# A change to a kernel

A Trainium2 kernel in raw Bass. Each change is traced through the code before it is run; then its result is given, and at the end why.

## The inputs

The reference program's inputs, by name, type and shape:

~~~text
x: float32 [1024, 512]
src: int32 [17408]
dst: int32 [17408]
L0_gnn_weight: float32 [512, 512]
L0_gnn_bias: float32 [512]
L0_ffn_gate_w: float32 [512, 16]
L0_ffn_gate_b: float32 [16]
L0_ffn_w1: float32 [16, 512, 1024]
L0_ffn_b1: float32 [16, 1024]
L0_ffn_w2: float32 [16, 1024, 512]
L0_ffn_b2: float32 [16, 512]
L0_ffn_gamma: float32 [16, 512]
L0_ffn_beta: float32 [16, 512]
L1_gnn_gate_W: float32 [512, 4]
L1_gnn_gate_b: float32 [4]
L1_gnn_Wl: float32 [4, 2, 512, 512]
L1_gnn_bl: float32 [4, 2, 512]
L1_gnn_Wr: float32 [4, 2, 512, 512]
L1_ffn_controller: float32 [512, 16, 4]
L1_ffn_f1: float32 [512, 16, 4, 32]
L1_ffn_f2: float32 [16, 4, 32, 512]
~~~

## The kernel

This version passes the check below. Parts that the changes do not touch are left out, as marked.

~~~python
from contextlib import ExitStack
import concourse.bass as bass
import concourse.mybir as mybir
P = 128
ALU = mybir.AluOpType
ACT = mybir.ActivationFunctionType
AX = mybir.AxisListType
F32 = mybir.dt.float32
F16 = mybir.dt.float16
FR = mybir.dt.float32r
I32 = mybir.dt.int32
N, D = 1024, 512
TT, DC = N // P, D // P
LN_EPS = 1e-5
class Chain:
    def __init__(self, sem):
        self.eng, self.sem, self.n = None, sem, 0
    def on(self, eng):
        self.eng = eng
        return self
    def __call__(self, ins):
        self.n += 1
        ins.then_inc(self.sem, 1)
        self.eng.wait_ge(self.sem, self.n)
class Kit:
    def __init__(self, nc, ctx):
        self.nc = nc
        self.semaphores = set()
        self.dve_chain = Chain(self.sem(ctx, "dve_own"))
        self.pool_chain = Chain(self.sem(ctx, "pool_own"))
    def sb(self, ctx, name, shape, dt=F32):
        return ctx.enter_context(self.nc.sbuf_tensor(name, shape, dt))
    def ps(self, ctx, name, shape, dt=F32):
        return ctx.enter_context(self.nc.psum_tensor(name, shape, dt))
    def sem(self, ctx, name):
        handle = ctx.enter_context(self.nc.semaphore(name))
        assert handle.num not in self.semaphores
        self.semaphores.add(handle.num)
        return handle
def rsqrt_steps(dve, step, out, var, eps, half, tmp):
    step(dve.tensor_scalar(half, var, eps, None, ALU.add))
    dve.tensor_scalar(tmp.bitcast(I32), half.bitcast(I32), 1, None, ALU.logical_shift_right)
    step(dve.tensor_scalar(half, half, -0.5, None, ALU.mult))
    step(dve.tensor_scalar(out.bitcast(I32), tmp.bitcast(I32), -1.0, float(0x5F3759DF), ALU.mult, ALU.add))
    for _ in range(3):
        if len(out.shape) == 2 and out.shape[1] == 1:
            step(dve.tensor_scalar(tmp, out, out, half, ALU.mult, ALU.mult))
        else:
            step(dve.tensor_tensor(tmp, out, out, ALU.mult))
            step(dve.tensor_tensor(tmp, tmp, half, ALU.mult))
        step(dve.scalar_tensor_tensor(out, tmp, 1.5, out, ALU.add, ALU.mult))
def row_stats(dve, st, t):
    return dve.bn_stats(st.stats[:, t, :], st.x[:, t, :])
def norm_stats(dve, step, st):
    for t in range(TT):
        ins = dve.bn_aggr(st.mv[:, t, :], st.stats[:, t, :])
    step(ins)
    step(dve.tensor_copy(st.var[:, :], st.mv[:, :, 1]))
    rsqrt_steps(dve, step, st.rstd[:, :], st.var[:, :], LN_EPS, st.half[:, :], st.tmp[:, :])
def norm_tile(dve, st, xn, t):
    return dve.tensor_scalar(xn[:, t, :], st.x[:, t, :], st.mv[:, t, 0:1], st.rstd[:, t:t + 1],
                             ALU.subtract, ALU.mult)
def product(pe, ps, left, right, n, start, stop, **kw):
    terms = [(a, b, i) for i in range(n) for a, b in ((0, 0), (0, 1), (1, 0))]
    for u, (a, b, i) in enumerate(terms):
        ins = pe.matmul(ps, left(a, i), right(b, i), start=start and u == 0, stop=stop and u == len(terms) - 1, **kw)
    return ins
E = 17408
EC = E // P
G = 5
ECP = EC + 2 * G
WD = 64
NW = N // WD
WN = WD * TT
CODE = 8
LB = 8
VISITS = 2 * G
GROUPS = -(-EC // G)
EXTRA = (GROUPS - 2) * NW
COUNT_MAX = 4095
class Persistent:
    def __init__(self, kit, ctx, graph_ctx):
# ... lines 83 to 95 left out
        self.rest_dram = kit.nc.dram_tensor("rest_dram", (P, TT, N), F32, kind="Internal").ap()
def turn_tile(pe, ps, st, t, xn_ready, xnT_ready, xnT_turned):
    pe.wait_ge(xn_ready, t + 1)
    if t >= 2:
        pe.wait_ge(xnT_ready, t - 1)
    for c in range(DC):
        ins = pe.transpose(ps[:, t % 2, c * P:(c + 1) * P], st.xn[:, t, c * P:(c + 1) * P], st.ident[:, :])
    ins.then_inc(xnT_turned, 1)
def take_tile(act, ps, st, t, xnT_ready, xnT_turned):
    act.wait_ge(xnT_turned, t + 1)
    act.activation(st.xnT[:, :, t * P:(t + 1) * P], ps[:, t % 2, :].rearrange("p (c m) -> p c m", m=P), ACT.Copy
                   ).then_inc(xnT_ready, 1)
def stage_graph(kit, st, x, src, dst, weight, bias):
    nc = kit.nc
    with ExitStack() as ctx:
# ... lines 111 to 182 left out
        with nc.Block() as block:
# ... lines 184 to 220 left out
            def _(dve):
# ... lines 222 to 294 left out
                with dve.Fori(0, extras) as i:
                    chunk = dve.value_load(extra_c[0:1, bass.ds(i, 1)], min_val=0, max_val=EC)
                    w = dve.value_load(extra_w[0:1, bass.ds(i, 1)], min_val=0, max_val=NW - 1)
                    for k in range(G):
                        dve.wait_ge(slots_free, i * G + (k + 1))
                        dve.tensor_scalar(hot_code[:, k, :], iota_16[:, :], ends[:, 1, bass.ds(chunk + k, 1)],
                                          shift[:, bass.ds(w, 1)], ALU.subtract, ALU.is_equal).then_inc(slots_full, 1)
                    dve.wait_ge(slots_free, i * G + 2 * G)
                    dve.tensor_tensor(exact[:, :, bass.ds(w * WD, WD)], exact[:, :, bass.ds(w * WD, WD)],
                                      ps_c[:, 0, :].rearrange("p (d h) -> p h d", h=TT), ALU.add
                                      ).then_inc(extra_taken, 1)
                def take_window(w):
                    dve.wait_ge(slots_free, extras * G + (w * VISITS + VISITS + G))
                    dve.tensor_tensor(exact[:, :, w * WD:(w + 1) * WD], exact[:, :, w * WD:(w + 1) * WD],
                                      ps_c[:, w % 2, :].rearrange("p (d h) -> p h d", h=TT), ALU.add
                                      ).then_inc(window_taken, 1)
                for w in range(NW):
# ... lines 312 to 314 left out
                    for i in range(VISITS):
                        dve.wait_ge(slots_free, extras * G + (w * VISITS + i + 1))
                        dve.tensor_scalar(hot_code[:, i % G, :], iota_16[:, :], ends[:, 1, bass.ds(first + i, 1)],
                                          float(-WN * w), ALU.subtract, ALU.is_equal).then_inc(slots_full, 1)
                    if w >= 1:
                        take_window(w - 1)
# ... lines 321 to 330 left out
                rsqrt_steps(dve, step, dinv[:, :], deg[:, :], 1.0, st.half[:, :], st.tmp[:, :])
                dve.nop().then_inc(dinv_ready, 1)
                dve.wait_ge(h_ready, TT)
                for t in range(TT):
# ... lines 335 to 356 left out
                with dve.If(dve.value_load(st.many[0:1, 0:1], min_val=0, max_val=1)):
                    for i in range(2 * TT):
# ... lines 359 to 362 left out
                        dve.tensor_tensor(rest[:, i % 2, :], exact[:, s, half], st.countT[:, s, half].bitcast(F32),
                                          ALU.subtract).then_inc(rest_ready, 1)
            @block.tensor
            def _(pe):
# ... lines 367 to 381 left out
                def weigh(m, c):
                    pe.wait_ge(xnT_ready, m + 1)
                    ins = pe.matmul(ps_m[:, m % 4, :], st.xnT[:, c, m * P:(m + 1) * P], wgt[:, c, :],
                                    start=c == 0, stop=c == DC - 1)
                    if c == DC - 1:
                        ins.then_inc(h_done, 1)
                def turn_count(t):
                    for half in range(2):
                        if t >= 1:
                            pe.wait_ge(turned_taken, t)
                        else:
                            pe.wait_ge(xnT_ready, TT)
                        for j in range(4):
                            ins = pe.transpose(ps_t[:, half, j * P:(j + 1) * P],
                                               exact[:, 4 * half + j, t * P:(t + 1) * P], st.ident[:, :])
                        ins.then_inc(turned, 1)
                pe.nop().then_inc(slots_free, G)
                pe.wait_ge(w_in, 32)
                pe.wait_ge(consts, 2)
                pe.wait_ge(table_ready, 1)
                def low_hot(chunk, i):
                    return hot_lo[:, bass.ds(chunk + i, 1), :].rearrange("p o m -> p (o m)")
                extras = pe.value_load(most[0:1, 0:1], min_val=1, max_val=EXTRA)
                low = pe.value_load(most[0:1, 1:2], min_val=1, max_val=EC // LB)
                pe.nop().then_inc(extra_taken, 1)
                with pe.Fori(0, extras) as i:
                    chunk = pe.value_load(extra_c[0:1, bass.ds(i, 1)], min_val=0, max_val=EC)
# ... lines 409 to 458 left out
                def low_hots(k):
                    for i in range(LB):
                        c = k * LB + i
                        ins = act.activation(away[:, k % 2, i, :], iota_16[:, 0:P], ACT.Abs, bias=ends[:, 0, c:c + 1])
                    ins.then_inc(away_ready, 1)
                    act.wait_ge(away_ready, k + 1)
                    act.activation(hot_lo[:, k * LB:(k + 1) * LB, :], away[:, k % 2, :, :], ACT.Relu,
                                   bias=1.0, scale=-1.0).then_inc(lo_ready, 1)
# ... lines 467 to 473 left out
                def take_h(m):
                    act.wait_ge(h_done, m + 1)
                    act.activation(h[:, m, :], ps_m[:, m % 4, :], ACT.Copy).then_inc(h_ready, 1)
                def take_sign(t):
                    for half in range(2):
                        act.wait_ge(turned, 2 * t + half + 1)
                        ins = act.activation(sign[:, t, half * 512:(half + 1) * 512], ps_t[:, half, :], ACT.Sign)
                    ins.then_inc(sign_ready, 1)
                    for half in range(2):
                        ins = act.activation(ps_t[:, half, :], ps_t[:, half, :], ACT.Copy,
                                             accum_out=deg_half[:, half, t:t + 1])
                    ins.then_inc(turned_taken, 1)
# ... lines 486 to 501 left out
EX, F, TOPK = 16, 1024, 2
FC = F // P
MAXT = N * TOPK // P + EX - 1
LISTS = 32
STEPS = 11
W2Q = 4
class LoopChain:
    def __init__(self, eng, sem, start):
        self.eng, self.sem, self.start, self.n = eng, sem, start, 0
    def __call__(self, ins):
        self.n += 1
        ins.then_inc(self.sem, 1)
        self.eng.wait_ge(self.sem, self.start + self.n)
def stage_moe(kit, st, gate_w, gate_b, w1, b1, w2, b2, gamma, beta):
    nc = kit.nc
    xn_dram = nc.dram_tensor("xn_dram", (N, D), F32, kind="Internal").ap()
    y_dram = nc.dram_tensor("y_dram", ((MAXT + 2) * P, D), F32, kind="Internal").ap()
    with ExitStack() as outer:
# ... lines 520 to 534 left out
        def load_w1(sp, e, b):
            sp.dma_start(w1_sb[:, b, :, :], w1[bass.ds(e, 1)].rearrange("e (c p) f -> p (e c) f", p=P)
                         ).then_inc(w1_in[b], 16)
            for i, v in enumerate((b2, gamma, beta)):
                sp.dma_start(affine[:, b, i, :], v[bass.ds(e, 1)].rearrange("e d -> (e d)").partition_broadcast(P)
                             ).then_inc(affine_in[b], 16)
        def load_w2(sp, e):
            sp.dma_start(w2_sb[:, :, :], w2[bass.ds(e, 1)].rearrange("e (f p) d -> p (e f) d", p=P)
                         ).then_inc(w2_in, 16)
        with ExitStack() as ctx:
# ... lines 545 to 555 left out
            before = sb("before", [P, P])
            score = sb("score", [P, TT, EX])
            best = sb("best", [P, TT, 8])
            which = sb("which", [P, TT, 8], mybir.dt.uint32)
# ... lines 560 to 591 left out
            with nc.Block() as block:
# ... lines 593 to 608 left out
                def _(pool):
                    step = kit.pool_chain.on(pool)
                    pool.iota(iota_i[:, :], pattern=[[1, P]], base=0, channel_multiplier=0)
                    pool.iota(node_i[:, :], pattern=[[P, TT]], base=0, channel_multiplier=1)
                    step(pool.memset(before[:, :], 1.0))
                    pool.affine_select(out=before[:, :], in_=before[:, :], compare_op=ALU.is_ge, fill=0.0,
                                       base=-1, pattern=[[1, P]], channel_multiplier=-1).then_inc(consts, 1)
                    pool.wait_ge(xn_stored, 16)
                    pool.wait_ge(listed_ready, 1)
                    pool.indirect_dma_start(out=rows[:, :], out_offset=None, in_=xn_dram,
                                            in_offset=bass.IndirectOffsetOnAxis(ap=rowlist[:, 0:1], axis=0)
                                            ).then_inc(rows_in, 16)
                @block.vector
                def _(dve):
                    step = kit.dve_chain.on(dve)
                    norm_stats(dve, step, st)
                    for t in range(TT):
# ... lines 626 to 637 left out
                    for t in range(TT):
                        dve.max_index(which[:, t, :], best[:, t, :], score[:, t, :])
                    dve.tensor_tensor(gap[:, :], best[:, :, 1], best[:, :, 0], ALU.subtract).then_inc(gap_ready, 1)
                    dve.wait_ge(gap_ready, 1)
                    step(dve.tensor_copy(which_f[:, :, :], which[:, :, 0:TOPK]))
# ... lines 643 to 665 left out
                    step(dve.tensor_tensor_scan(upto[:, :], st.ones[:, 0:EX], tiles[:, :], 0.0, ALU.mult, ALU.add))
                    step(dve.tensor_tensor(start[:, :], upto[:, :], tiles[:, :], ALU.subtract))
                    dve.tensor_copy(table[0:1, 0, :], tiles[0:1, :])
                    dve.tensor_copy(table[0:1, 1, :], start[0:1, :])
# ... lines 670 to 724 left out
                def _(act):
                    for t in range(TT):
                        take_tile(act, ps_t, st, t, xnT_ready, xnT_turned)
                    for q in range(2):
                        act.wait_ge(scored_T, q + 1)
                        act.activation(scoreT[:, q * 512:(q + 1) * 512], ps_q[:, q, :], ACT.Copy
                                       ).then_inc(scoreT_ready, 1)
                    act.wait_ge(gap_ready, 1)
                    act.activation(ratio[:, :], gap[:, :], ACT.Exp).then_inc(ratio_ready, 1)
        with ExitStack() as ctx:
# ... lines 735 to 741 left out
            y = sb("y", [P, D])
            y_norm = sb("y_norm", [P, D])
            y_out = sb("y_out", [P, D])
            zeros = sb("zeros", [P, D])
            stat = sb("stat", [P, 6])
            mean = sb("mean", [P, 2])
            rs = sb("rs", [P, 3])
            ps_x = kit.ps(ctx, "ps_x", [P, DC, P])
            ps_h = kit.ps(ctx, "ps_h", [P, FC, P])
# ... lines 751 to 755 left out
            y_done, y_taken = sem("y_done"), sem("y_taken")
            y_normed, y_scaled = sem("y_normed"), sem("y_scaled")
            y_ready, y_stored = sem("y_ready"), sem("y_stored")
            own = sem("own3")
            zeros_ready, zeros_stored = sem("zeros_ready"), sem("zeros_stored")
            def expert(eng, pair, b, of_first=None):
                e = pair * 2 + b
                if of_first is None:
                    before = eng.value_load(table[0:1, 1, bass.ds(e, 1)], min_val=0, max_val=MAXT - 1)
                else:
                    before = (of_first[2] + of_first[1]).with_bounds(min_val=0, max_val=MAXT - 1)
                tiles = eng.value_load(table[0:1, 0, bass.ds(e, 1)], min_val=1, max_val=TT)
                return e, tiles, before
            with nc.Block() as block:
                @block.sync
                def _(sp):
                    sp.wait_ge(w2_ready, W2Q)
                    load_w2(sp, 1)
                    with sp.Fori(0, EX // 2 - 1) as pair:
                        this = None
                        for b in range(2):
                            this = e, tiles, before = expert(sp, pair, b, this)
                            sp.wait_ge(w2_ready, (e + 2) * W2Q)
                            load_w2(sp, e + 2)
                            sp.wait_ge(y_ready, before + tiles + 1)
                            load_w1(sp, e + 2, b)
                    _, n, before = expert(sp, EX // 2 - 1, 1)
                    sp.wait_ge(zeros_ready, 1)
                    with sp.Fori(0, before * -1 - n + (MAXT + 1)) as i:
                        tile = (before + n + 1 + i).with_bounds(min_val=0, max_val=MAXT + 1)
                        sp.dma_start(y_dram[bass.ds(tile * P, P), :], zeros[:, :]).then_inc(zeros_stored, 16)
                        sp.wait_ge(zeros_stored, (i + 1) * 16)
                @block.gpsimd
                def _(pool):
                    def gather():
                        pool.indirect_dma_start(out=rows[:, :], out_offset=None, in_=xn_dram,
                                                in_offset=bass.IndirectOffsetOnAxis(ap=index[:, :], axis=0)
                                                ).then_inc(rows_in, 16)
                    def gather_and_scale(g, pair, b):
                        pool.wait_ge(rows_turned, g + 2)
                        following = (g + 2).with_bounds(min_val=0, max_val=LISTS + 1)
                        pool.tensor_copy(index[:, :], rowlist[:, bass.ds(following, 1)]).then_inc(index_ready, 1)
                        pool.wait_ge(index_ready, 1)
                        pool.wait_ge(index_ready, g + 2)
                        gather()
                        pool.wait_ge(affine_in[b], (pair + 1) * 48)
                        pool.wait_ge(y_normed, g + 1)
                        pool.wait_ge(y_stored, (g + 1) * 16)
                        pool.tensor_tensor(y_out[:, :], y_norm[:, :], affine[:, b, 1, :], ALU.mult
                                           ).then_inc(y_scaled, 1)
                        pool.wait_ge(y_scaled, g + 1)
                        pool.tensor_tensor(y_out[:, :], y_out[:, :], affine[:, b, 2, :], ALU.add
                                           ).then_inc(y_ready, 1)
                        pool.wait_ge(y_ready, g + 2)
                    pool.wait_ge(rows_turned, 1)
                    pool.tensor_copy(index[:, :], rowlist[:, 1:2]).then_inc(index_ready, 1)
                    pool.wait_ge(index_ready, 1)
                    gather()
                    pool.memset(y_out[:, :], 0.0).then_inc(y_ready, 1)
                    with pool.Fori(0, EX // 2) as pair:
                        this = None
                        for b in range(2):
                            this = _, tiles, before = expert(pool, pair, b, this)
                            with pool.Fori(0, tiles) as j:
                                gather_and_scale(before + j, pair, b)
                    last = pool.value_load(table[0:1, 1, EX - 1:EX], min_val=0, max_val=MAXT - 1)
                    n = pool.value_load(table[0:1, 0, EX - 1:EX], min_val=1, max_val=TT)
                    pool.wait_ge(rows_in, (last + n + 2) * 16)
                    pool.tensor_tensor(y_norm[:, 0:1], affine[:, 1, 1, 0:1], affine[:, 1, 1, 0:1], ALU.mult)
                @block.tensor
                def _(pe):
                    def turn(g):
                        pe.wait_ge(rows_in, (g + 1) * 16)
                        for c in range(DC):
                            ins = pe.transpose(ps_x[:, c, :], rows[:, c * P:(c + 1) * P], st.ident[:, :])
                        ins.then_inc(rows_turned, 1)
                    turn(0)
                    with pe.Fori(0, EX // 2) as pair:
                        this = None
                        for b in range(2):
                            this = _, tiles, before = expert(pe, pair, b, this)
                            with pe.Fori(0, tiles) as j:
                                g = before + j
                                pe.wait_ge(w1_in[b], (pair + 1) * 16)
                                pe.wait_ge(rowsT_ready, g + 1)
                                for f in range(FC):
                                    if f % 4 == 0:
                                        pe.wait_ge(h_taken, (g + 1) * 2 + (f // 4 - 1))
                                    for c in range(DC):
                                        ins = pe.matmul(ps_h[:, f, :], w1_sb[:, b, c, f * P:(f + 1) * P],
# ... lines 846 to 858 left out
                def _(act):
                    def take_rows(g):
                        act.wait_ge(rows_turned, g + 1)
                        act.activation(rowsT[:, :, :], ps_x[:, :, :], ACT.Copy).then_inc(rowsT_ready, 1)
                    def store(g):
                        act.wait_ge(y_ready, g + 1)
                        act.dma_start(y_dram[bass.ds(g * P, P), :], y_out[:, :]).then_inc(y_stored, 16)
                    def split_w2(number, b):
                        act.wait_ge(w2_in, number * 16)
                        for i in range(W2Q):
                            part = slice(i * FC // W2Q, (i + 1) * FC // W2Q)
                            act.activation(w2_hl[:, b, 0, part, :], w2_sb[:, part, :], ACT.Copy).then_inc(w2_high, 1)
                    act.nop().then_inc(h_taken, 2)
                    take_rows(0)
                    split_w2(1, 0)
                    with act.Fori(0, EX // 2) as pair:
                        this = None
                        for b in range(2):
                            this = e, tiles, before = expert(act, pair, b, this)
                            with act.Fori(0, tiles) as j:
                                g = (before + j).with_bounds(min_val=0, max_val=MAXT - 1)
                                for f in range(FC):
                                    if f % 4 == 0:
                                        act.wait_ge(h_done, g * 2 + (f // 4 + 1))
                                        act.wait_ge(y_done, g + 1)
                                    ins = act.activation(hT[:, f, :], ps_h[:, f, :], ACT.Gelu,
                                                         bias=b1T[:, bass.ds(e * FC + f, 1)])
                                    if f % 4 == 3:
                                        ins.then_inc(h_taken, 1)
                                        act.wait_ge(h_taken, g * 2 + (f // 4 + 3))
                                        act.activation(hT_hl[:, 0, f - 3:f + 1, :], hT[:, f - 3:f + 1, :], ACT.Copy
                                                       ).then_inc(h_high, 1)
                                take_rows(g + 1)
                                store(g)
                                with act.If(act.value_load(first[0:1, bass.ds(g, 1)], min_val=0, max_val=1)):
                                    split_w2(e + 2, 1 - b)
                    _, n, last = expert(act, EX // 2 - 1, 1)
                    store((last + n).with_bounds(min_val=1, max_val=MAXT))
                    act.wait_ge(y_stored, (last + n + 1) * 16)
                    act.activation(hT[:, 0, 0:1], hT[:, 0, 0:1], ACT.Copy)
                @block.vector
                def _(dve):
                    dve.memset(zeros[:, :], 0.0).then_inc(zeros_ready, 1)
                    def split_w2(number, b):
                        for i in range(W2Q):
                            part = slice(i * FC // W2Q, (i + 1) * FC // W2Q)
                            dve.wait_ge(w2_high, number * W2Q + (i + 1 - W2Q))
                            dve.tensor_tensor(w2_hl[:, b, 1, part, :], w2_sb[:, part, :],
                                              w2_hl[:, b, 0, part, :].bitcast(F32), ALU.subtract).then_inc(w2_ready, 1)
                    split_w2(1, 0)
                    dve.nop().then_inc(y_taken, 1)
                    dve.nop().then_inc(y_done, 1)
                    with dve.Fori(0, EX // 2) as pair:
                        this = None
                        for b in range(2):
                            this = e, tiles, before = expert(dve, pair, b, this)
                            with dve.Fori(0, tiles) as j:
                                g = (before + j).with_bounds(min_val=0, max_val=MAXT - 1)
                                for i in range(2):
                                    dve.wait_ge(h_high, g * 2 + (i + 1))
                                    half = slice(i * 4, i * 4 + 4)
                                    dve.tensor_tensor(hT_hl[:, 1, half, :], hT[:, half, :],
                                                      hT_hl[:, 0, half, :].bitcast(F32), ALU.subtract
                                                      ).then_inc(hT_ready, 1)
                                with dve.If(dve.value_load(first[0:1, bass.ds(g, 1)], min_val=0, max_val=1)):
                                    split_w2(e + 2, 1 - b)
                                step = LoopChain(dve, own, g * STEPS)
                                dve.wait_ge(affine_in[b], (pair + 1) * 48)
                                dve.wait_ge(y_done, g + 2)
                                ins = dve.tensor_tensor(y[:, :], ps_y[:, :], affine[:, b, 0, :], ALU.add)
                                ins.then_inc(y_taken, 1)
                                dve.wait_ge(y_taken, g + 2)
                                step(dve.bn_stats(stat[:, :], y[:, :]))
                                dve.memset(rs[:, 0:1], 0.0)
                                step(dve.bn_aggr(mean[:, :], stat[:, :]))
                                rsqrt_steps(dve, step, rs[:, 0:1], mean[:, 1:2], LN_EPS, rs[:, 1:2], rs[:, 2:3])
                                dve.wait_ge(y_ready, g + 1)
                                dve.tensor_scalar(y_norm[:, :], y[:, :], mean[:, 0:1], rs[:, 0:1],
                                                  ALU.subtract, ALU.mult).then_inc(y_normed, 1)
                                dve.wait_ge(y_normed, g + 1)
                                assert step.n == STEPS
        with ExitStack() as ctx:
            sem = lambda n: kit.sem(ctx, n)
            taken = kit.sb(ctx, "taken", [P, TOPK, TT, D])
            rows_in = [sem(f"rows_in4_{i}") for i in range(TT // 2)]
            with nc.Block() as block:
                @block.gpsimd
                def _(pool):
                    for t in range(TT):
                        for k in range(TOPK):
                            pool.indirect_dma_start(out=taken[:, k, t, :], out_offset=None, in_=y_dram,
                                                    in_offset=bass.IndirectOffsetOnAxis(
                                                        ap=place[:, k, t:t + 1], axis=0)).then_inc(rows_in[t // 2], 16)
                @block.vector
                def _(dve):
                    step = kit.dve_chain.on(dve)
                    for t in range(TT):
                        dve.wait_ge(rows_in[t // 2], 64)
                        for k in range(TOPK):
                            step(dve.scalar_tensor_tensor(st.x[:, t, :], taken[:, k, t, :], weight[:, t, k:k + 1],
                                                          st.x[:, t, :], ALU.mult, ALU.add))
                        row_stats(dve, st, t)
GX, LAYERS = 4, 2
HQ = 4
def sum_rows(pe, ps, st, rows, t, many, rest, rest_in, rest_used, number, ready=None):
    for s in range(TT):
        if ready is not None:
            pe.wait_ge(ready, s + 1)
        if s == TT - 1:
            with pe.If(many):
                pe.wait_ge(rest_in, number * 16)
                for r in range(TT):
                    for part in range(2):
                        ins = pe.matmul(ps, rest[:, r, :], rows[:, part, r, :], start=False, stop=False,
                                        skip_group_check=True)
                ins.then_inc(rest_used, 1)
        for part in range(2):
            ins = pe.matmul(ps, st.countT[:, s, t * P:(t + 1) * P], rows[:, part, s, :],
                            start=s == 0 and part == 0, stop=s == TT - 1 and part == 1, skip_group_check=True)
    return ins
def load_rest(pool, st, rest, rest_in, rest_used, tiles, steps):
    many = pool.value_load(st.many[0:1, 0:1], min_val=0, max_val=1)
    with pool.If(many):
        with pool.Fori(0, steps) as step:
            with pool.Fori(0, tiles) as t:
                pool.wait_ge(rest_used, step * tiles + t + 1)
                pool.dma_start(rest[:, :, :].bitcast(F32), st.rest_dram[:, :, bass.ds(t * P, P)]).then_inc(rest_in, 16)
                pool.wait_ge(rest_in, (step * tiles + t + 1) * 16)
def stage_sage(kit, st, gate_w, gate_b, wl, bl, wr):
    nc = kit.nc
    hT_dram = nc.dram_tensor("hT_dram", (GX, 2, D, N), F32, kind="Internal").ap()
# ... lines 990 to 1003 left out
        def load_first(sp, e, b):
            for i, m in enumerate((wl, wr)):
                sp.dma_start(w[:, b, i, :, :], m[bass.ds(e, 1), 0, :, :].rearrange("e (c p) n -> p (e c) n", p=P)
                             ).then_inc(w1_in[b], 16)
        def load_h(sp, hT, e, q):
            for a in range(2):
                sp.dma_start(hT(q)[:, a, :, :].bitcast(F32),
                             hT_dram[bass.ds(e, 1), a, :, q * N // HQ:(q + 1) * N // HQ]
                             .rearrange("e (c p) n -> p (e c) n", p=P)).then_inc(h_in[q], 16)
# ... lines 1013 to 1019 left out
def load_second(sp, w, w_in, wl, wr, e):
    for i, m in enumerate((wl, wr)):
        sp.dma_start(w[:, i, :, :], m[bass.ds(e, 1), 1, :, :].rearrange("e (c p) n -> p (e c) n", p=P)
                     ).then_inc(w_in, 16)
def sage_inputs(kit, st, gate_w, gate_b, bl, prob, inv, bias, rest, xnT, meanT, xn, load_first, w1_in):
    nc = kit.nc
    with ExitStack() as ctx:
        sb = lambda *a: kit.sb(ctx, *a)
        sem = lambda n: kit.sem(ctx, n)
        xn_hl = sb("xn_hl", [P, 2, TT, D], FR)
        mean = sb("mean5", [P, 2, D])
        gw = sb("gw5", [P, DC, GX])
        gw_hl = sb("gw_hl5", [P, 2, DC, GX], FR)
# ... lines 1033 to 1046 left out
        TURNS = [("xn", 0)] + [u for t in range(1, TT) for u in (("xn", t), ("mean", t - 1))] + [("mean", TT - 1)]
        with nc.Block() as block:
            @block.sync
            def _(sp):
                sp.dma_start(gw[:, :, :], gate_w.rearrange("(c p) e -> p c e", p=P)).then_inc(loaded, 16)
                sp.dma_start(gb[:, :], gate_b.partition_broadcast(P)).then_inc(loaded, 16)
                sp.dma_start(bias_rows[:, :], bl.rearrange("e l (c p) -> (e l c) p", p=P)).then_inc(loaded, 16)
                for b in range(2):
                    load_first(sp, b, b)
                for b in range(2):
                    sp.wait_ge(w1_in[b], 32)
            @block.gpsimd
            def _(pool):
                load_rest(pool, st, rest, rest_in, rest_used, TT, 1)
            @block.vector
            def _(dve):
                step = kit.dve_chain.on(dve)
                norm_stats(dve, step, st)
                for t in range(TT):
                    norm_tile(dve, st, xn, t).then_inc(xn_ready, 1)
                for t in range(TT):
                    dve.wait_ge(high_ready, t + 1)
                    dve.tensor_tensor(xn_hl[:, 1, t, :], xn[:, t, :], xn_hl[:, 0, t, :].bitcast(F32), ALU.subtract
                                      ).then_inc(low_ready, 1)
                dve.wait_ge(gw_high, 1)
                dve.tensor_tensor(gw_hl[:, 1, :, :], gw[:, :, :], gw_hl[:, 0, :, :].bitcast(F32), ALU.subtract
                                  ).then_inc(gw_ready, 1)
                step(dve.tensor_scalar(inv[:, :], st.deg_in[:, :], 1.0, None, ALU.max))
                step(dve.reciprocal(inv[:, :], inv[:, :]))
                step(dve.scalar_tensor_tensor(inv[:, :], st.deg_in[:, :], 0.0, inv[:, :], ALU.is_gt, ALU.mult))
                for t in range(TT + 1):
                    if t < TT:
                        dve.wait_ge(sum_done, t + 1)
                        if t >= 2:
                            dve.wait_ge(turned, TURNS.index(("mean", t - 2)) + 1)
                        dve.tensor_scalar(mean[:, t % 2, :], ps_a[:, t % 2, :], inv[:, t:t + 1], None, ALU.mult
                                          ).then_inc(mean_ready, 1)
                    for what, tile in ((("xn", t),) if t < TT else ()) + ((("mean", t - 1),) if t >= 1 else ()):
                        i, out = TURNS.index((what, tile)), {"xn": xnT, "mean": meanT}[what]
                        dve.wait_ge(turned_high, i + 1)
                        dve.tensor_tensor(out[:, 1, :, tile * P:(tile + 1) * P], ps_t[:, i % 2, :, :],
                                          out[:, 0, :, tile * P:(tile + 1) * P].bitcast(F32), ALU.subtract
                                          ).then_inc(turned_low, 1)
                dve.wait_ge(bias_turned, 1)
# ... lines 1091 to 1096 left out
            def _(pe):
                def turn(what, t):
                    i = TURNS.index((what, t))
                    if i >= 2:
                        pe.wait_ge(turned_low, i - 1)
                    for c in range(DC):
                        rows = xn[:, t, c * P:(c + 1) * P] if what == "xn" else mean[:, t % 2, c * P:(c + 1) * P]
                        ins = pe.transpose(ps_t[:, i % 2, c, :], rows, st.ident[:, :])
                    ins.then_inc(turned, 1)
# ... lines 1106 to 1108 left out
                pe.transpose(ps_b[:, :], bias_rows[:, :], st.ident[0:n, 0:n]).then_inc(bias_turned, 1)
                pe.nop().then_inc(rest_used, 1)
                for t in range(TT + 1):
                    if t < TT:
# ... lines 1113 to 1117 left out
                    if t >= 1:
# ... lines 1119 to 1125 left out
                        pe.wait_ge(mean_ready, t)
                        turn("mean", t - 1)
            @block.scalar
            def _(act):
                for t in range(TT):
                    act.wait_ge(xn_ready, t + 1)
                    act.activation(xn_hl[:, 0, t, :], xn[:, t, :], ACT.Copy).then_inc(high_ready, 1)
                    if t == TT - 1:
                        act.wait_ge(loaded, 48)
                        act.activation(gw_hl[:, 0, :, :], gw[:, :, :], ACT.Copy).then_inc(gw_high, 1)
                for i, (what, t) in enumerate(TURNS):
                    out = {"xn": xnT, "mean": meanT}[what]
                    act.wait_ge(turned, i + 1)
                    act.activation(out[:, 0, :, t * P:(t + 1) * P], ps_t[:, i % 2, :, :], ACT.Copy
                                   ).then_inc(turned_high, 1)
def sage_first_layers(kit, st, wl, wr, prob, gate, bias, xnT, meanT, w, load, w_in, w2_in, hT_dram,
                      hT_first, load_h, stored):
    nc = kit.nc
    PAIRS = GX // 2
    UNITS = [(b, j) for b in range(2) for j in range(DC)]
    def over_pairs(eng, body):
        with eng.Fori(0, PAIRS - 1) as pair:
            body(pair, False)
        body(PAIRS - 1, True)
    with ExitStack() as ctx:
# ... lines 1151 to 1159 left out
        which = sb("which5", [P, TT, 8], mybir.dt.uint32)
# ... lines 1161 to 1168 left out
        with nc.Block() as block:
            @block.sync
            def _(sp):
                def store(pair, b, j):
                    u = (pair * 2 + b) * DC + j
                    sp.wait_ge(low, u * 2 + 4)
                    sp.dma_start(hT_dram[bass.ds(pair * 2 + b, 1), :, j * P:(j + 1) * P, :]
                                 .rearrange("e a p n -> p (e a) n"), h_hl[:, j % 2, :, :].bitcast(F32)
                                 ).then_inc(stored[j % 2], 16)
# ... lines 1178 to 1194 left out
            def _(pool):
                pool.iota(iota_i[:, :], pattern=[[1, GX]], base=0, channel_multiplier=0).then_inc(consts, 1)
            @block.scalar
            def _(act):
                def split_w(pair, b, j):
                    if j == 0:
                        act.wait_ge(w_in[b], (pair + 1) * 32)
                    act.wait_ge(done, ((pair * 2 + b) * DC + j) * 2 + 1)
                    act.activation(w_hl[:, j % 2, 0, :, :, :].rearrange("p i c m -> p (i c) m"),
                                   w[:, b, :, :, j * P:(j + 1) * P].rearrange("p i c m -> p (i c) m"),
                                   ACT.Copy).then_inc(w_high, 1)
                def relu(pair, b, j):
                    u = (pair * 2 + b) * DC + j
                    for q in range(2):
# ... lines 1209 to 1216 left out
                        act.activation(h_hl[:, j % 2, 0, q * 512:(q + 1) * 512], h[:, q, :], ACT.Copy
                                       ).then_inc(high, 1)
                def body(pair, last):
                    act.activation(bias_now[:, :], bias[:, bass.ds(pair * (2 * LAYERS * DC), 2 * LAYERS * DC)],
                                   ACT.Copy).then_inc(bias_moved, 1)
                    act.wait_ge(bias_moved, pair + 1)
                    for b, j in UNITS:
                        if (b, j) != UNITS[-1]:
                            split_w(pair, *UNITS[b * DC + j + 1])
                        elif not last:
                            split_w(pair + 1, 0, 0)
                        if last and b == 1 and j == 0:
                            act.wait_ge(logits, 1)
                            act.activation(prob[:, :, 0:GX], prob[:, :, 0:GX], ACT.Exp).then_inc(exp_done, 1)
                        relu(pair, b, j)
                for slot in range(2):
                    act.nop().then_inc(stored[slot], 16)
                split_w(0, 0, 0)
                over_pairs(act, body)
            @block.vector
            def _(dve):
                def split_w(u, b, j):
                    dve.wait_ge(w_high, u + 1)
                    dve.tensor_tensor(w_hl[:, j % 2, 1, :, :, :].rearrange("p i c m -> p (i c) m"),
                                      w[:, b, :, :, j * P:(j + 1) * P].rearrange("p i c m -> p (i c) m"),
                                      w_hl[:, j % 2, 0, :, :, :].rearrange("p i c m -> p (i c) m")
                                      .bitcast(F32), ALU.subtract).then_inc(w_ready, 1)
                def softmax(step):
                    step(dve.tensor_copy(iota[:, :], iota_i[:, :]))
                    step(dve.tensor_reduce(peak[:, :], prob[:, :, 0:GX], AX.X, ALU.max))
                    dve.tensor_tensor(prob[:, :, 0:GX], prob[:, :, 0:GX],
                                      peak[:, :].unsqueeze(2).broadcast_to([P, TT, GX]), ALU.subtract
                                      ).then_inc(logits, 1)
                def choose(step):
# ... lines 1251 to 1261 left out
                    for k in range(TOPK):
# ... lines 1263 to 1267 left out
                        else:
                            step(dve.tensor_tensor(pick[:, :, :], pick[:, :, :], prob[:, :, 0:GX], ALU.mult))
                            step(dve.tensor_tensor(gate[:, :, :], gate[:, :, :], pick[:, :, :], ALU.add))
                def body(pair, last):
                    for b, j in UNITS:
                        u = (pair * 2 + b) * DC + j
                        if (b, j) != UNITS[-1]:
                            split_w(u + 1, *UNITS[b * DC + j + 1])
                        elif not last:
                            split_w(u + 1, 0, 0)
                        for q in range(2):
                            dve.wait_ge(high, u * 2 + (q + 1))
                            half = h_hl[:, j % 2, :, q * 512:(q + 1) * 512]
                            dve.tensor_tensor(half[:, 1, :], h[:, q, :], half[:, 0, :].bitcast(F32),
                                              ALU.subtract).then_inc(low, 1)
                        if last and b == 0 and j == 2:
                            dve.wait_ge(consts, 1)
# ... lines 1285 to 1288 left out
                step = kit.dve_chain.on(dve)
                dve.nop().then_inc(low, 2)
                split_w(0, 0, 0)
                over_pairs(dve, body)
            @block.tensor
            def _(pe):
                pe.nop().then_inc(done, 3)
                pe.nop().then_inc(relued, 4)
                def body(pair, last):
                    for b, j in UNITS:
                        u = (pair * 2 + b) * DC + j
                        pe.wait_ge(w_ready, u + 1)
                        for q in range(2):
                            pe.wait_ge(relued, u * 2 + (q + 1))
                            product(pe, ps[:, (2 * j + q) % 4, :],
                                    lambda a, i: w_hl[:, j % 2, a, i // DC, i % DC, :],
                                    lambda a, i: (meanT, xnT)[i // DC][:, a, i % DC, q * 512:(q + 1) * 512],
                                    2 * DC, True, True).then_inc(done, 1)
                over_pairs(pe, body)
def sage_second_layers(kit, st, wl, wr, bl, gate, inv, rest, w, w_in, hT_first, load_h, h_in, stored):
    nc = kit.nc
    with ExitStack() as ctx:
# ... lines 1311 to 1326 left out
        def over_experts(eng, body):
            with eng.Fori(0, GX - 1) as e:
                body(e, False)
            body(GX - 1, True)
        with nc.Block() as block:
            @block.sync
            def _(sp):
                def load_bias(e, b):
                    sp.dma_start(bias[:, b, :], bl[bass.ds(e, 1), 1, :].rearrange("e d -> (e d)")
                                 .partition_broadcast(P)).then_inc(bias_in, 16)
# ... lines 1337 to 1350 left out
            def _(pool):
                load_rest(pool, st, rest, rest_in, rest_used, TT, GX)
            @block.scalar
            def _(act):
                def split_w(number, i):
                    act.wait_ge(w_in, number)
                    act.activation(w_hl[:, i, 0, :, :], w[:, i, :, :], ACT.Copy).then_inc(w_high, 1)
                split_w(32, 0)
                def body(e, last):
                    for t in range(TT):
                        act.wait_ge(hw_done, e * TT + (t + 1))
# ... lines 1362 to 1373 left out
            def _(dve):
                def split_w(number, i):
                    dve.wait_ge(w_high, number)
                    dve.tensor_tensor(w_hl[:, i, 1, :, :], w[:, i, :, :], w_hl[:, i, 0, :, :].bitcast(F32),
                                      ALU.subtract).then_inc(w_ready, 1)
                split_w(1, 0)
                dve.nop().then_inc(r_taken, 2)
                def body(e, last):
                    step = LoopChain(dve, own, e * (2 * TT))
                    def add(t):
                        dve.wait_ge(relued, e * TT + (t + 1))
                        step(dve.tensor_tensor(st.x[:, t, :], st.x[:, t, :], z[:, t % 2, :], ALU.add))
                        if last:
                            row_stats(dve, st, t)
                    for t in range(TT):
                        dve.wait_ge(hw_high, e * TT + (t + 1))
                        dve.tensor_tensor(hw[:, 1, t, :], ps_w[:, t % 2, :], hw[:, 0, t, :].bitcast(F32),
                                          ALU.subtract).then_inc(hw_ready, 1)
                        if t == 0:
                            split_w(e * 2 + 2, 1)
                    for t in range(TT):
# ... lines 1395 to 1400 left out
                        dve.wait_ge(z_ready, e * TT + (t + 1))
                        dve.nop().then_inc(r_taken, 1)
                        if t >= 1:
                            add(t - 1)
# ... lines 1405 to 1410 left out
            def _(pe):
                many = pe.value_load(st.many[0:1, 0:1], min_val=0, max_val=1)
                pe.nop().then_inc(rest_used, 1)
                pe.nop().then_inc(hw_ready, 2)
                def body(e, last):
                    TQ = TT // HQ
# ... lines 1417 to 1435 left out
TG, SE, SF = 16, 64, 32
NG = N // TG
GT = P // TG
QC = SE * SF // P
TIE = 1e-6
QB = 4
QQ = QC // QB
GS = GT * 4
# ... lines 1444 to 1493 left out
            def _(sp):
                sp.dma_start(ctl[:, :, :], controller.rearrange("(c p) e s -> p c (e s)", p=P)).then_inc(loaded, 16)
                sp.dma_start(f1_sb[:, :, :], f1.rearrange("(c p) e s f -> p c (e s f)", p=P)).then_inc(f_in, 16)
                sp.wait_ge(taken_done, TT * DC)
                sp.dma_start(f2_sb[:, :, :], f2.rearrange("e s f d -> (e s f) d")
                             .rearrange("(q p) d -> p q d", p=P)).then_inc(f2_in, 16)
                for t in range(TT):
                    sp.wait_ge(out_ready, t + 1)
                    sp.dma_start(out[t * P:(t + 1) * P, :], st.x[:, t, :]).then_inc(out_stored, 16)
                sp.wait_ge(out_stored, TT * 16)
# ... lines 1504 to 1630 left out
                def spend(t):
                    for q in range(QQ):
                        if t == 0:
                            pe.wait_ge(hidden_ready, q + 1)
                            pe.wait_ge(f2_in, 16)
                        else:
                            pe.wait_ge(z_ready, (t - 1) * QQ + q + 1)
                        for b in range(QB):
                            ins = pe.matmul(ps_w[b * GS:(b + 1) * GS, q, :], hidden[:, q * QB + b, t, :],
                                            f2_sb[:, q * QB + b, :], start=True, stop=True,
                                            tile_position=(0, b * GS), skip_group_check=True)
                        ins.then_inc(z_done, 1)
# ... lines 1643 to 1683 left out
def gnn_ffn_kernel(nc, x, src, dst, weights, out):
    with ExitStack() as ctx:
        kit = Kit(nc, ctx)
        with ExitStack() as graph_ctx:
            st = Persistent(kit, ctx, graph_ctx)
            stage_graph(kit, st, x, src, dst, *weights[0:2])
            stage_moe(kit, st, *weights[2:10])
            stage_sage(kit, st, *weights[10:15])
        stage_sets(kit, st, *weights[15:18], out)
_INS = ["x", "src", "dst", "L0_gnn_weight", "L0_gnn_bias", "L0_ffn_gate_w", "L0_ffn_gate_b", "L0_ffn_w1", "L0_ffn_b1",
        "L0_ffn_w2", "L0_ffn_b2", "L0_ffn_gamma", "L0_ffn_beta", "L1_gnn_gate_W", "L1_gnn_gate_b", "L1_gnn_Wl",
        "L1_gnn_bl", "L1_gnn_Wr", "L1_ffn_controller", "L1_ffn_f1", "L1_ffn_f2"]
def kernel(**inputs):
# ... lines 1697 to 1701 left out
    for name in _INS:
        a = np.ascontiguousarray(inputs[name])
        arrays[f"in_{name}"] = a
        args.append(nc.dram_tensor(f"in_{name}", a.shape, mybir.dt.from_np(a.dtype), kind="ExternalInput").ap())
    out = nc.dram_tensor("out_0", (N, D), F32, kind="ExternalOutput").ap()
# ... lines 1707 to 1710 left out
~~~

## The check

Each version is built for the chip and then run in the instruction-level simulator with its race detector on. The run must end, and the outputs must be finite and agree with the reference within bounds. A version can fail by a data race, a semaphore race, a deadlock, NaN or inf, wrong values, a read of memory that it has not written, or a refusal by the build. The simulator fills memory that was never written with NaN and refuses most reads of bytes that still belong to an earlier tile.

## Change 1, to the kernel above

~~~diff
--- before.py
+++ after.py
@@ -799,11 +799,11 @@
                         pool.wait_ge(index_ready, g + 2)
                         gather()
                         pool.wait_ge(affine_in[b], (pair + 1) * 48)
-                        pool.wait_ge(y_normed, g + 1)
+                        pool.wait_ge(y_normed, g + 2)
                         pool.wait_ge(y_stored, (g + 1) * 16)
                         pool.tensor_tensor(y_out[:, :], y_norm[:, :], affine[:, b, 1, :], ALU.mult
                                            ).then_inc(y_scaled, 1)
-                        pool.wait_ge(y_scaled, g + 1)
+                        pool.wait_ge(y_scaled, g + 3)
                         pool.tensor_tensor(y_out[:, :], y_out[:, :], affine[:, b, 2, :], ALU.add
                                            ).then_inc(y_ready, 1)
                         pool.wait_ge(y_ready, g + 2)
@@ -908,6 +908,14 @@
                     split_w2(1, 0)
                     dve.nop().then_inc(y_taken, 1)
                     dve.nop().then_inc(y_done, 1)
+                    dve.nop().then_inc(y_scaled, 2)
+                    def norm():
+                        return dve.tensor_scalar(y_norm[:, :], y[:, :], mean[:, 0:1], rs[:, 0:1],
+                                                 ALU.subtract, ALU.mult).then_inc(y_normed, 1)
+                    step = kit.dve_chain.on(dve)
+                    dve.memset(mean[:, :], 0.0)
+                    dve.memset(rs[:, :], 0.0)
+                    step(dve.memset(y[:, :], 0.0))
                     with dve.Fori(0, EX // 2) as pair:
                         this = None
                         for b in range(2):
@@ -920,6 +928,9 @@
                                     dve.tensor_tensor(hT_hl[:, 1, half, :], hT[:, half, :],
                                                       hT_hl[:, 0, half, :].bitcast(F32), ALU.subtract
                                                       ).then_inc(hT_ready, 1)
+                                    if i == 0:
+                                        dve.wait_ge(y_scaled, g + 1)
+                                        norm()
                                 with dve.If(dve.value_load(first[0:1, bass.ds(g, 1)], min_val=0, max_val=1)):
                                     split_w2(e + 2, 1 - b)
                                 step = LoopChain(dve, own, g * STEPS)
@@ -932,11 +943,8 @@
                                 dve.memset(rs[:, 0:1], 0.0)
                                 step(dve.bn_aggr(mean[:, :], stat[:, :]))
                                 rsqrt_steps(dve, step, rs[:, 0:1], mean[:, 1:2], LN_EPS, rs[:, 1:2], rs[:, 2:3])
-                                dve.wait_ge(y_ready, g + 1)
-                                dve.tensor_scalar(y_norm[:, :], y[:, :], mean[:, 0:1], rs[:, 0:1],
-                                                  ALU.subtract, ALU.mult).then_inc(y_normed, 1)
-                                dve.wait_ge(y_normed, g + 1)
                                 assert step.n == STEPS
+                    norm()
         with ExitStack() as ctx:
             sem = lambda n: kit.sem(ctx, n)
             taken = kit.sb(ctx, "taken", [P, TOPK, TT, D])
~~~

### Trace

1. The hunks in order.
 - Pool: the wait on `y_normed` moves from `g + 1` to `g + 2`, and the wait on `y_scaled` from `g + 1` to `g + 3`. Buffers: `y_norm`, `y_out`, `affine`.
 - DVE prologue: a nop adds 2 to `y_scaled`; `norm()` is defined (reads `y`, `mean`, `rs`; writes `y_norm`; adds 1 to `y_normed`); `step` becomes the kit's DVE chain; `mean`, `rs` and `y` are zeroed.
 - DVE loop: after the first half of `hT_hl`, `dve.wait_ge(y_scaled, g + 1)` and `norm()`.
 - DVE tail of the loop: the wait on `y_ready`, the old normalisation and its own wait on `y_normed` go. After the loops there is one bare `norm()`.

2. Which tile does each `norm()` serve? In iteration 0 it uses the zeroed statistics, and `y_normed` becomes 1. In iteration 1 it uses tile 0's `y`, `mean`, `rs`, and `y_normed` becomes 2. In iteration g it serves tile g-1 and makes the count g+1. With T tiles, iteration T-1 serves tile T-2 (count T), and the last call serves tile T-1 (count T+1). Pool for tile g waits `y_normed >= g + 2`, which is exactly tile g's count. For the last tile that is T+1, and the bare call supplies it.

3. Initial data. `mean`, `rs` and `y` are written by three memsets; only the `y` memset is stepped. VectorE's queue is strict FIFO, and the chain wait precedes the loop, in whose first trip further waits precede `norm()`. The same shape stands in `norm_stats`, where only the last `bn_aggr` of eight is stepped. Values are 0, so (0-0)*0 = 0, finite. `LoopChain` still counts 2 + 3 + 6 = 11 = `STEPS`. The chain on `kit.dve_chain` is called once outside every loop, so its Python count matches.

4. `y_scaled` arithmetic. The nop gives 2. Pool's multiply for tile k makes it k+3, and Pool then waits `g + 3`: correct. Could Pool's increment race with the nop's? Pool's first multiply waits `y_normed >= 2`, incremented by DVE long after the nop, so those are ordered.

5. Does iteration g's `norm()` wait for the right reader? It overwrites tile g-2's `y_norm`. Pool's multiply of tile g-2 makes `y_scaled` (g-2)+3 = g+1, the waited value. For g=0 and g=1 the nop's 2 suffices, and no reader exists. For g=5 the wait is 6, met by the multiply of tile 3. In-loop reuse is guarded.

6. Do tile g-1's statistics survive until iteration g's `norm()`? `y` is next written by `ins = dve.tensor_tensor(y[:, :], ps_y...` later in the same trip; `rs[:, 0:1]` and `mean` come later still. These are same-engine overwrites behind the reading instruction. `dve.wait_ge(y_done, g + 2)` stands between `norm()` and these overwrites. `norm()`'s inputs were waited for: `bn_aggr` and the final `scalar_tensor_tensor` are stepped, and `y` has `dve.wait_ge(y_taken, g + 2)`.

7. Can the delay deadlock? Act's `store(g)` waits `y_ready >= g + 1`, the add for tile g-1, which needs `norm()` of iteration g, which needs `h_high >= g*2 + 1`. Act issues that before `store(g)`. DVE's `split_w2` needs Act's copies after `store(g)`, but DVE has already passed `norm()`. Pool's multiply of tile g-1 needs `y_stored >= g * 16`, hence `store(g-1)` from the previous trip. Sync's `load_w1` waits for all of expert e's tiles; the last is scaled during the next expert's first trip, whose weights sit in the other slot, loaded earlier. At the end `store(T)` waits `y_ready >= T + 1`, reached after the bare `norm()`. No cycle appears in the printed lines.

8. `affine` slot b is reloaded only after `sp.wait_ge(y_ready, before + tiles + 1)`, which still follows Pool's last reads for that expert. DVE's read of `affine[:, b, 0, :]` precedes the same tile's normalisation. This also closes.

9. The bare `norm()`. It writes `y_norm` for tile T-1 with no wait in front of it. The buffer holds tile T-2, which Pool reads in `pool.tensor_tensor(y_out[:, :], y_norm[:, :], affine[:, b, 1, :], ALU.mult`. By the count of step 5 this overwrite should follow `y_scaled >= T + 1`. The last wait DVE performed on that semaphore is iteration T-1's, with value T, which proves only that tile T-3 was read.

10. Does another chain order it? With T = 20: iteration 19's `norm()` gives `y_normed` 20, which releases Pool's multiply of tile 18.
 - DVE then waits `h_high >= 40`. Act issues those copies before `store(19)`; the latest store behind it is `store(18)`, which waited `y_ready >= 19`, the add of tile 17. Not tile 18.
 - DVE waits `y_done >= 21`, from PE. Rows reach PE through gathers: `gather_and_scale(g)` issues the gather that `turn(g+2)` consumes, before its own multiply. Even `turn(20)` proves only the gather of `gather_and_scale(18)`, not its multiply.
 - `affine_in[1] >= 128+`: that is (7+1)*48 = 384, satisfied by Sync's load for expert 15, issued after expert 13's tiles. Not tile 18.
 - The `If(first[...])` branch could tie DVE to Act's copies after `store(g)`. The writer of `first` is left out, but expert 15 cannot take it usefully: `split_w2(17, 0)` would wait for a 17th w2 load, and `load_w2` is issued only for experts up to 15.
 - The chain waits on `own` concern DVE alone, and `y_taken` is DVE's own increment.
 PE's remaining lines (846 to 858) are left out; none of the printed waits by PE touches `y_scaled` or `y_ready`.

11. The removed `dve.wait_ge(y_ready, g + 1)` formerly covered this: for g = T-1 it waited T, the add of tile T-2, after the multiply. Its replacement exists only inside the loop. Engines run independently and are ordered only by semaphores, as the Trainium skill's architecture overview states. So Pool's read of tile T-2 and DVE's last write of `y_norm` are unordered on every execution, even if matmuls and statistics usually give Pool time to finish.

12. Weighing: counts, initial values, liveness and in-loop reuse hold. The fault is the drained last call, a write-after-read on SBUF `y_norm` between DVE and Pool. In practice the values may be right, since Pool has most of a trip, but a race detector should report the pair. The forecast is a data race, with slight doubt from the unseen PE lines.

Verdict before the run: it fails with a data race (chance of passing: 6 in 100).

### Result

The version failed with a data race.

~~~text
RaceCondition: Single-core race (core 0)
WRITE(y_norm) without proper synchronization with prior op READ(y_norm) which is Pool instruction #116, but this WRITE is only synchronized with Pool instructions through #114.
Prior Instruction I-5921 :  PL TensorTensor wait:S[y_stored]>=R[Pool_tmp_5918] out=[dt.float32@y_out_set:[[512, 128], [1, 512]]] in=[dt.float32@y_norm_set:[[512, 128], [1, 512]], dt.float32@affine_set+512:[[3072, 128], [1, 512]]] op=AluOpType.mult  update:S[y_scaled]++1
Current Instruction I-6928 : DVE TensorScalarPtr out=[dt.float32@y_norm_set:[[512, 128], [1, 512]]] in=[dt.float32@y_set:[[512, 128], [1, 512]], dt.float32@mean_set:[[2, 128], [1, 1]], dt.float32@rs_set:[[3, 128], [1, 1]]] op0=AluOpType.subtract reverse0=False op1=AluOpType.mult reverse1=False apply_transpose=False is_tensor_scalar_addr=False is_scalar_tensor_tensor=False is_tensor_tensor_scan=False negate_second_output=False  update:S[y_normed]++1
~~~

## Trying a fix

Step 9 found it: I-6928 is the bare `norm()`, I-5921 Pool's multiply of tile T-2. Offset 512 in `affine` is slot 0, so that tile is expert 14's. The repair supplies `y_scaled >= T + 1` on DVE, with T read from `table`, leaving the delayed normalisation intact.

~~~diff
--- before.py
+++ after.py
@@ -945,4 +945,6 @@
                                 rsqrt_steps(dve, step, rs[:, 0:1], mean[:, 1:2], LN_EPS, rs[:, 1:2], rs[:, 2:3])
                                 assert step.n == STEPS
+                    _, n, last = expert(dve, EX // 2 - 1, 1)
+                    dve.wait_ge(y_scaled, last + n + 1)
                     norm()
         with ExitStack() as ctx:
~~~

The nop's 2 plus T-1 multiplies, tiles 0 to T-2, make exactly T + 1, so the overwrite follows the last reader. The multiply of tile T-1 waits for this `norm()`, so its increment comes after the new wait and cannot race or deadlock it. Act already reads the same two table entries after its loops. The remaining risk is a later fault that the stop at I-6928 hid, which seems small. Chance of passing: 92 in 100.

The patched version passed the check.

The run confirms that the bare `norm()` lacked only this order, and that the counts and liveness hold in the simulator; it was not run on a chip. The patch cures the fault. The wait asks for exactly tile T-2's multiply, so it gives up only the last call's freedom to overtake that read; the delayed normalisation stays whole.

## Why change 1 failed

A drain call that overwrites a shared buffer needs the same proof of the last read as the in-loop call. In the passing kernel the removed `dve.wait_ge(y_ready, g + 1)` gave it: at g = T-1 it required tile T-2's add, which follows the multiply.

On a chip. The Trainium skill's architecture overview says engines run in parallel, ordered only by semaphores, and calls unsynchronised access a real hazard. A chip could therefore write over rows Pool still reads; whether the timing would ever show it is not run.

The trace in hindsight. The forecast was right, and by the right cause. Step 9 decided it; step 10 tried other chains, and the message confirms that none of them orders the pair.

Step 10 prints "`affine_in[1] >= 128+`", which is wrong; the value is (7+1)*48 = 384, as the same line goes on to say.

The PE lines left out and the writer of `first` remained doubts; the message settles that they give no ordering. The patched version, which adds only the wait and the table loads that give its value, settles the liveness of step 7 in the simulator.

To carry over. When a pipelined step is moved one trip later and a drain call is added after the loop, check that the drain is ordered after the buffer's last reader: by the same buffer-reuse wait as the in-loop call, with the count for one trip further, or by another chain of waits that includes that read.
